# A change to a kernel

A Trainium2 kernel in raw Bass. Each change is traced through the code before it is run; then its result is given, and at the end why.

## The kernel

This version passes the check below. Parts that the changes do not touch are left out, as marked.

~~~python
from contextlib import ExitStack
import concourse.bass as bass
from concourse import mybir
F32 = mybir.dt.float32
I32 = mybir.dt.int32
BF16 = mybir.dt.bfloat16
F32R = mybir.dt.float32r
ACT = mybir.ActivationFunctionType
ALU = mybir.AluOpType
AX = mybir.AxisListType
P = 128
B, S, D = 8, 512, 256
C = D // P
TB = S // P
R = B * TB
Q = 32
J = P // Q
W = D // J
G = 8
NST = 64
HB = 64
NB = S // HB
RB = B * NB
CP = 8
NCH = P // CP
IT = S // G // 2
KP = P // IT
# ... lines 28 to 30 left out
CAP = int(-(-1.25 * B * S * K // NE))
CT = CAP // P
HALF = CAP // 2
DX = D + 2
XG = 2 * CT * DX
XGP = -(-XG // 8) * 8
EW = 2 * C * F + 3 * D
N = B * S
PIECES = NE
EPS = 1e-8
WARM = 8
GR = 2 * TB
NGR = R // GR
TURNS = [[(0, t, 6, t) for t in range(4)], [(1, t, 7, t) for t in range(4)], [(c, 4, 6, c) for c in range(2)]]
EARLY = 4
AHEAD = EARLY - 1
def build(nc, x_tok, x_steps, h0_gate, wx_d, wh_d, b_rec_d, pack_d,
          gate_w, gate_b, router_w, router_b, sh_gate, sh_up, sh_down, ex_gate, ex_up, ex_down,
          ident_d, tri_d, resets_d, iota_e_d, out):
    k_pad = nc.dram_tensor("k_pad", [D, 2 * HB], F32).ap()
    slots_in = nc.dram_tensor("slots_in", [NE * CAP, DX], F32).ap()
    with ExitStack() as ctx:
        def sb(name, shape, dt=F32):
            return ctx.enter_context(nc.sbuf_tensor(name, shape, dt))
        def sem(name):
            return ctx.enter_context(nc.semaphore(name))
# ... lines 57 to 65 stand in the diff
        lam = sb("lam", [P, P])
        gb = sb("gb", [P, 3, C])
        rw = sb("rw", [P, C, Q])
        rb = sb("rb", [P, NE])
        ident = sb("ident", [P, P])
        tri = sb("tri", [P, 2, P])
        resets = sb("resets", [P, NE, GR + 1])
        iota_e = sb("iota_e", [P, NE])
        zero = sb("zero", [P, 512])
        sw_hi = sb("sw_hi", [P, EW], F32R)
        spare = sb("spare", [P, 512])
        share = sb("share", [P, 2, CT])
        dest = sb("dest", [P, 2, CT], I32)
        xst = sb("xst", [P, 2, C, G, B])
        ones = spare[0:1, 0:G * B]
        shared = ExitStack()
        wx = shared.enter_context(nc.sbuf_tensor("wx", [P, C, D], F32))
        wh = shared.enter_context(nc.sbuf_tensor("wh", [P, C, D], F32))
        gw = shared.enter_context(nc.sbuf_tensor("gw", [P, 3, C, D], F32))
        big = shared.enter_context(nc.sbuf_tensor("big", [P, R * D], F32))
        uT = big[:, :].rearrange("p (n k t b) -> p n k t b", n=NB, k=C, b=B)
        hidT = big[:, :].rearrange("p (c r t) -> p c r t", c=C, t=P)
        tok = shared.enter_context(nc.sbuf_tensor("tok", [P, R * DX], F32))
        u_tok = tok[:, 0:R * D].rearrange("p (c r) -> p c r", r=RB)
        hid_tok = tok[:, :].rearrange("p (r d) -> p r d", d=DX)
        hring = tok[:, 7168:7168 + 2 * G * C * B].rearrange("p (n k b) -> p n k b", n=2 * G, k=C)
        mid = shared.enter_context(nc.sbuf_tensor("mid", [P, R * D], F32))
        x1T = mid[:, :].rearrange("p (c r t) -> p c r t", c=C, t=P)
        blank = mid[:, 0:CT * DX].rearrange("p (t d) -> p t d", t=CT)
        arena = shared.enter_context(nc.sbuf_tensor("arena", [P, 11776], F32))
        def part(at, shape):
# ... lines 97 to 99 left out
            v = arena[:, at:at + n]
# ... lines 101 to 107 left out
        tz = mid[:, :].rearrange("p (c t) -> p c t", t=HB)
        qd = part(0, [P, HB])
        pw = part(8192, [2, CP, NST])
        xc = part(9216, [2, CP, RB])
        d0 = part(10240, [2, CP, RB])
        kq = part(11264, [KP, HB])
        ksb = part(11520, [HB])
        cblk = part(11584, [KP, C * KP])
        gbuf = part(0, [2 * C, 4, 512])
        scratch = [tok[:, (R - GR) * DX:]] * (NGR - 1) + [arena[:, 4096:8192]]
        rt = [w[:, 0:14 * GR * NE].rearrange("p (m n) -> p m n", m=14) for w in scratch]
        sm = [w[:, 14 * GR * NE:14 * GR * NE + 16 * GR].rearrange("p (m n) -> p m n", m=16) for w in scratch]
        idx = arena[:, 11280:11280 + K * R].bitcast(I32).rearrange("p (k r) -> p k r", k=K)
        wt = part(11344, [2, R])
# ... lines 122 to 124 left out
        def in_mid(at):
            return mid[:, at:at + 512]
# ... lines 127 to 131 left out
        sact3 = [mid[:, at:at + 1536].rearrange("p (f t) -> p f t", f=3) for at in (0, 1536, 3072, 5632)]
        xg = mid[:, 0:XG].rearrange("p (z t d) -> p z t d", z=2, t=CT)
        esil = mid[:, 5144:5784].rearrange("p (z t) -> p z t", z=2)
        eprod = mid[:, 5784:6424].rearrange("p (z t) -> p z t", z=2)
        yo = arena[:, 0:2560].rearrange("p (z t d) -> p z t d", z=2, t=CT)
        ew = arena[:, 2560:2560 + 2 * EW].rearrange("p (z w) -> p z w", z=2)
        home = out[0:N, :].rearrange("(p r) d -> p r d", r=R)
# ... lines 139 to 144 left out
        place("weights_rest", [P, OLD - EW + R * D + R * DX + 2584], F32)
# ... lines 146 to 149 left out
        place("mid_end", [P, R * D - 6424 - 3 * 512], F32)
# ... lines 151 to 163 left out
        place("big_rest", [P, R * D - 9 * CAP - EW], F32)
        ew_hi = place("ew_hi", [P, 2, EW])
        ew_lo0 = place("ew_lo0", [P, EW])
        place("tok_rest", [P, R * DX - 3 * EW], F32)
# ... lines 168 to 170 left out
        place("mid_rest", [P, R * D - XGP - 2 * C * CAP], F32)
# ... lines 172 to 176 left out
            return i - 1 + z, 1 - z
        def one_on(i, z):
            return i + z, 1 - z
        gate_of = lambda w: w[:, 0:C * F].rearrange("p (c f) -> p c f", c=C)
        up_of = lambda w: w[:, C * F:2 * C * F].rearrange("p (c f) -> p c f", c=C)
        down_of = lambda w: w[:, 2 * C * F:EW].rearrange("p (f d) -> p f d", f=3)
        swg, swu, swd = gate_of(sw), up_of(sw), down_of(sw)
        ps = ctx.enter_context(nc.psum_tensor("ps", [P, 8, 512], F32))
        names = """s_first s_const s_x s_ps0 s_zero s_dtm s_dta s_lam s_kq s_kqe s_kc s_qd s_kmm s_kev s_xdone s_hist
            s_utr s_uev s_uea s_sz s_pa s_pe s_d0 s_tz s_tmm s_xc s_qmm s_x1 s_c s_out
            s_x1tr s_x1ev s_fmm s_cmm s_fi s_sa s_ic s_ln s_dif s_ex s_hid s_htr s_hev s_hadd s_lg s_z s_e s_cnt s_rank s_idx s_wt
            s_sw s_swhi s_swlo s_gu s_shhi s_shlo s_sahi s_salo s_smm s_ssil s_sact s_sdn s_sacc s_sc s_zf
            s_blank s_rows s_dest s_xtr s_xhi s_xev s_whg s_wlg s_whd s_wld s_emm s_esil s_eact s_ehi s_elo s_edn s_eev""".split()
        sems = {n: sem(n) for n in names}
        (s_first, s_const, s_x, s_ps0, s_zero, s_dtm, s_dta, s_lam, s_kq, s_kqe, s_kc, s_qd, s_kmm, s_kev, s_xdone, s_hist,
         s_utr, s_uev, s_uea, s_sz, s_pa, s_pe, s_d0, s_tz, s_tmm, s_xc, s_qmm, s_x1, s_c, s_out,
         s_x1tr, s_x1ev, s_fmm, s_cmm, s_fi, s_sa, s_ic, s_ln, s_dif, s_ex, s_hid, s_htr, s_hev, s_hadd, s_lg, s_z, s_e, s_cnt, s_rank, s_idx, s_wt,
         s_sw, s_swhi, s_swlo, s_gu, s_shhi, s_shlo, s_sahi, s_salo, s_smm, s_ssil, s_sact, s_sdn, s_sacc, s_sc, s_zf,
         s_blank, s_rows, s_dest, s_xtr, s_xhi, s_xev, s_whg, s_wlg, s_whd, s_wld, s_emm, s_esil, s_eact, s_ehi, s_elo, s_edn, s_eev) = [sems[n] for n in names]
        s_xs = [sem("s_xs0"), sem("s_xs1")]
        s_kst = sem("s_kst")
# ... lines 198 to 203 stand in the diff
        s_yst = [sem("s_yst0"), sem("s_yst1")]
        s_ewg = [sem("s_ewg0"), sem("s_ewg1")]
# ... lines 206 to 211 stand in the diff
        FIRST_LOADED, LOADED, LATE = 16 * len(first), 16, 16 * len(late)
        NT = 2 * C
        LATER = (2, 3, 5, 7)
        NIN = 3 * (C + 1)
        SLOTS = NB
        INPUTS = {1: (0, 1), 2: (1, 3), 3: (3, 4), 4: (4, 6), 5: (6, 7), 6: (7, NIN)}
        def gate_bank(t, q):
            return (2 * t) % 6 + q if q < 2 else 2 + t
        def shared_banks(nf):
            if nf < 3 * AHEAD:
                return ((0, 1), (4, 5), (4, 5))[nf % 3]
            return nf % 2, 2 + nf % 2
        def sums_at(bank, t, o):
            if o == 0:
                at = B * (G // 2 * (t % 2) + t // 2)
                return ps[:, bank, at:at + B]
            return ps[:, LATER[2 * bank + t % 2], B * (t // 2):B * (t // 2) + B]
        def columns(j, o):
            return slice(P * o + Q * j, P * o + Q * j + Q)
        def u_out(engine, copy, half, done):
            for n in range(half, 2 * NB, 2):
                tb, bq = n // 2, n % 2
                engine.wait_ge(s_utr, n + 1)
                copy(u_tok.rearrange("p c (b t) -> p c b t", t=NB)[:, :, 4 * bq:4 * bq + 4, tb],
                     ps[:, 2 + n % 4, :].rearrange("p (b c) -> p c b", b=4)).then_inc(done, 1)
        @block.sync
        def _(sp):
# ... lines 239 to 243 left out
            sp.dma_start(k_pad[:, 0:HB].rearrange("(c p) t -> p c t", p=P), zero[:, 0:C * HB].rearrange("p (c t) -> p c t", c=C)).then_inc(s_kst, 16)
            sp.wait_ge(s_kst, 16)
            kv = k_pad[:, HB:2 * HB].rearrange("(k i c) t -> k i c t", k=C, c=KP)
# ... lines 247 to 249 left out
            def kernel_home(i):
                sp.wait_ge(s_kev, i + 1)
                for k in range(C):
                    sp.dma_start(kv[k, bass.ds(i, 1)].rearrange("o c t -> (o c) t"), ksb[KP * k:KP * k + KP]).then_inc(s_kst, 16)
            sp.wait_ge(s_blank, 1)
            with sp.Fori(0, PIECES) as i:
                ahead(i, 0)
                sp.dma_start(xtok[:, bass.ds(i * (R // PIECES), R // PIECES)], x_tok[:, bass.ds(i * (R // PIECES), R // PIECES)]).then_inc(s_x, 16)
# ... lines 258 to 265 left out
            kt = [bass.AP(k_pad.tensor, 2 * HB * P * k + 1, [[1, HB], [2 * HB, P], [1, HB]]) for k in range(C)]
            def toeplitz(m):
                for k in range(C):
                    sp.dma_start(tz[HB * k:HB * k + HB, bass.ds(m * CP, CP)], kt[k][:, bass.ds(m * CP, CP)]).then_inc(s_tz, 16)
            sp.wait_ge(s_zf, 16 * NE)
            with sp.Fori(PIECES + 1, IT) as i:
# ... lines 272 to 276 left out
            sp.wait_ge(s_kst, 16 * C * IT + 16)
            for k in range(C):
                sp.dma_start(tz[HB * k:HB * k + HB, P - CP:P], kt[k][:, P - CP:P]).then_inc(s_slot_tz[k], 16)
# ... lines 280 to 282 left out
            for m in range(2, NCH):
                sp.wait_ge(s_own, m - 1)
                sp.dma_start(tz[:, CP * (m % 2):CP * (m % 2) + CP], tz[:, CP * m:CP * m + CP]).then_inc(s_slot_tz[m % 2], 16)
# ... lines 286 to 306 left out
            sp.wait_ge(s_sc, 16 * R * K)
            sp.wait_ge(s_sdn, 2)
            for z in range(2):
                inputs(z, z)
            for b in range(B - 2, B):
                first_sum(b)
            with sp.Fori(0, NE // 2 - 1) as i:
                for z in range(2):
                    sp.wait_ge(s_wlg, 2 * i + z + 1)
                    gate_up_weights(z, 2 * i + z + 2)
                    sp.wait_ge(s_xtr, 6 * i + 3 * z + 3)
                    sp.wait_ge(s_dest, 2 * i + z + 1)
                    inputs(z, 2 * i + z + 2)
                    sp.wait_ge(s_wld, 2 * i + z + 1)
                    down_weights(z, 2 * i + z + 2)
            for z in range(2):
                sp.wait_ge(s_yst[z], 8 * CT * NE)
            sp.wait_ge(s_out, 16 * B)
        @block.gpsimd
        def _(pool):
            pool.memset(zero[:], 0.0).then_inc(s_zero, 1)
            pool.memset(blank, 0.0).then_inc(s_rows, 1)
            def kernel_args(i):
# ... lines 330 to 348 stand in the diff
            zeros = zero[:, 0:C * G * B].rearrange("p (k t b) -> p k t b", k=C, b=B)
            def keep(tb, i, half):
                group = hring[:, G * half:G * half + G][:, ::-1].rearrange("p t k b -> p k t b")
                pool.wait_ge(s_zero, 1)
                pool.wait_ge(s_h[0], 2 * G * i + G * half + G + 1)
                pool.wait_ge(s_h[1], 2 * G * i + G * half + G + 1)
                pool.tensor_tensor(uT[:, tb, :, bass.ds(i * (-2 * G) + (HB * (tb + 1) - G - G * half), G), :], group, zeros, ALU.add).then_inc(s_hist, 1)
            for tb in range(NB):
                with pool.Fori(IT // NB * tb, IT // NB * (tb + 1)) as i:
                    keep(tb, i, 0)
                    pool.wait_ge(s_zero, 1)
                    pool.wait_ge(s_kmm, i + 1)
                    pool.wait_ge(s_qd, i + 1)
                    kernel_args(i + 1)
                    keep(tb, i, 1)
            for m in range(2, NCH):
                pool.wait_ge(s_zero, 1)
                pool.wait_ge(s_tmm, m - 1)
                power_args(m)
                pool.wait_ge(s_xc, m)
                block_decays(m)
            pool.wait_ge(s_zf, 16 * NE)
            for g in range(NGR):
                rows = slice(GR * g, GR * (g + 1))
                pool.wait_ge(s_hev, 4 * g + 4)
                pool.wait_ge(s_wt, g + 1)
                pool.tensor_copy(hid_tok[:, rows, D], rows_to[:, rows])
                for k in range(K):
                    if k >= 1:
                        pool.wait_ge(s_sc, 16 * GR * (K * g + k))
                    pool.tensor_copy(hid_tok[:, rows, D + 1], wt[:, k, rows]).then_inc(s_rows, 1)
# ... lines 380 to 383 left out
            def rows_of(i, z):
                pool.wait_ge(s_xg[z], 16 * i + 16)
                if i > 0:
                    pool.wait_ge(s_yst[z], 16 * CT * i)
# ... lines 388 to 390 left out
            def results_home(i, z):
                pool.wait_ge(s_dest, 2 * i + z + 1)
                if i + z > 0:
                    pool.wait_ge(s_yst[1 - z], 16 * CT * (i + z))
                for t in range(CT):
                    pool.wait_ge(s_eev, 10 * i + 5 * z + t + 1)
                    pool.wait_ge(s_zero, 1)
                    pool.indirect_dma_start(out=out[:, :], out_offset=bass.IndirectOffsetOnAxis(ap=dest[:, z, t:t + 1], axis=0),
                                            in_=yo[:, z, t], in_offset=None, bounds_check=N + CAP - 1, oob_is_err=True, compute_op=ALU.add).then_inc(s_yst[z], 16)
# ... lines 400 to 407 left out
        def _(pe):
            pe.wait_ge(s_zero, 1)
            zero16 = zero[:].bitcast(BF16)
            def keep_up(columns):
                nc.tensor.matmul(ps[:, 6, 0:columns], zero16[:, 0:P], zero16[:, 0:columns], start=True, stop=True)
            def keep_groups_up(columns):
                for j in range(J):
                    nc.tensor.matmul(ps[Q * j:Q * j + Q, 6, 0:columns], zero16[:, 0:Q], zero16[:, 0:columns], start=True, stop=True, tile_position=(0, Q * j))
            def kernel_sums():
                for c in range(KP):
                    last = nc.tensor.matmul(ps[0:C * KP, 4, 0:HB], cblk[:, c], kq[:, c], start=c == 0, stop=c == KP - 1, skip_group_check=True, tile_position=(0, 0))
                last.then_inc(s_kmm, 1)
            def inputs_summed(bank, n):
                part, c = n // (C + 1), n % (C + 1) - 1
                o, at = ((0, slice(0, G)), (1, slice(0, G // 2)), (1, slice(G // 2, G)))[part]
                to = (bank, LATER[2 * bank], LATER[2 * bank + 1])[part]
                cols = B * (at.stop - at.start)
                for j in range(J):
                    if c < 0:
                        w, v = brow[0:1, columns(j, o)], ones[:, 0:cols]
                    else:
                        w, v = wx[:, c, columns(j, o)], xst[:, bank, c, at].rearrange("p t b -> p (t b)")
                    last = nc.tensor.matmul(ps[Q * j:Q * j + Q, to, 0:cols], w, v, start=c < 0, stop=c == C - 1,
                                            skip_group_check=True, tile_position=(0, Q * j))
                return last
            def state_product(bank, t, o, k, groups):
                n = bank * G + t
                for j in groups:
                    last = nc.tensor.matmul(sums_at(bank, t, o)[Q * j:Q * j + Q], wh[:, k, columns(j, o)], hring[:, (n - 1) % (2 * G), k],
                                            start=False, stop=k == C - 1, skip_group_check=True, tile_position=(0, Q * j))
# ... lines 438 to 464 left out
                    if n == G - 1:
                        pe.wait_ge(s_ps0, 1)
                        pe.wait_ge(s_kqe, i + 1)
                        pe.wait_ge(s_kc, i + 1)
                        kernel_sums()
            pe.wait_ge(s_state, 16)
            with pe.Fori(0, IT) as i:
                for bank in range(2):
                    steps(i, bank)
            pe.wait_ge(s_hist, 2 * IT + 2)
            pe.wait_ge(s_kev, IT)
            pe.wait_ge(s_late, LATE)
            for n in range(2 * NB):
                tb, bq = n // 2, n % 2
                if n >= 4:
                    pe.wait_ge((s_uev, s_uea)[n % 2], (n - 4) // 2 + 1)
                for b in range(4):
                    last = nc.tensor.transpose(ps[:, 2 + n % 4, b * P:(b + 1) * P], uT[:, tb].rearrange("p k t b -> p (k t) b")[:, :, 4 * bq + b], ident[:])
                last.then_inc(s_utr, 1)
            def rows_of_half(k):
                return slice(HB * k, HB * k + HB)
# ... lines 486 to 494 stand in the diff
            def own_block(z):
                for c in range(CP):
                    for k in range(C):
                        for odd in range(2):
# ... lines 499 to 513 stand in the diff
            pe.wait_ge(s_pe, 1)
            block_states(0)
            pe.wait_ge(s_tz, 16 * C * (NCH - 1))
            pe.wait_ge(s_qd, IT)
            with pe.Fori(0, NCH // 2) as i:
                for z in range(2):
# ... lines 520 to 536 stand in the diff
                        pe.wait_ge(*((s_hev, 3), (s_idx, 1))[c])
                    elif b >= 1:
                        pe.wait_ge(s_x1ev, 2 * (b - 1) + c + 1)
                    for tb in range(TB):
                        last = nc.tensor.transpose(ps[:, 6 + c, tb * P:(tb + 1) * P], xtok[:, 4 * b + tb, c * P:(c + 1) * P], ident[:])
                    last.then_inc(s_x1tr, 1)
            def hid_turned(b):
                pe.wait_ge(s_hid, 2 * b + 2)
                for c in range(C):
                    if b % 2 == 1:
                        pe.wait_ge(s_hev, 2 * (b - 1) + c + 1)
                    elif c == 0:
                        pe.wait_ge(s_z, b // 2 + 1)
                    elif b + 5 < B:
                        pe.wait_ge(s_x1ev, 2 * (b + 5) + 2)
                    else:
                        pe.wait_ge(s_idx, b // 2)
                    for tb in range(TB):
                        last = nc.tensor.transpose(ps[:, 6 + c, tb * P:(tb + 1) * P], hidT[:, c, 4 * b + tb, :], ident[:])
                    last.then_inc(s_htr, 1)
            def logits(g):
                if 2 * g + 5 < B:
# ... lines 559 to 562 left out
                for c in range(C):
                    for j in range(J):
                        last = nc.tensor.matmul(ps[Q * j:Q * j + Q, 6, 0:GR * Q].rearrange("p (r q) -> p r q", q=Q), rw[:, c],
                                                hidT[:, c, GR * g:GR * g + GR, Q * j:Q * j + Q], start=c == 0, stop=c == C - 1,
                                                skip_group_check=True, tile_position=(0, Q * j))
# ... lines 568 to 627 left out
            def inputs_turned(i, z, units):
                pe.wait_ge(s_xg[z], 16 * i + 16)
                for u in units:
                    if u == 2:
                        pe.wait_ge(s_xev, 6 * i + 3 * z + 1)
                    for c, t, bank, at in TURNS[u]:
                        last = nc.tensor.transpose(ps[:, bank, at * P:(at + 1) * P], xg[:, z, t, c * P:(c + 1) * P], ident[:])
# ... lines 635 to 709 left out
            def down(i, z, first, turn=None):
                pe.wait_ge(s_wld, 2 * i + z + 1)
                for t in range(CT):
# ... lines 713 to 738 left out
            inputs_turned(0, 0, (0, 1))
            shared_gate_up(B - 1, 2)
            shared_down(B - 2, (0, 0))
            gate_up(0, 0, True)
            shared_down(B - 1)
            for z in range(2):
                expert(0, z, z == 0, z == 1, True)
            with pe.Fori(1, NE // 2 - 1) as i:
                for z in range(2):
                    expert(i, z, False, False, True)
            expert(NE // 2 - 1, 0, False, False, True)
            gate_up(NE // 2 - 1, 1, False, range(4))
            down(NE // 2 - 1, 0, False)
            gate_up(NE // 2 - 1, 1, False, range(4, 6))
            down(NE // 2 - 1, 1, False)
        @block.scalar
        def _(act):
            act.dma_start(pack[:], pack_d).then_inc(s_const, 16)
            act.dma_start(wh[:], wh_d).then_inc(s_state, 16)
            act.preload_act_table(ACT.Tanh)
            act.wait_ge(s_const, LOADED)
# ... lines 760 to 765 stand in the diff
                for n in range(2 * G):
                    if n % G == 0:
                        act.wait_ge(s_hist, 2 * i + n // G + 1)
                    for o in range(C):
                        act.wait_ge(s_sum[o], 2 * G * i + n + 1)
                        nc.scalar.activation(hring[:, n, o], sums_at(n // G, n % G, o), ACT.Tanh).then_inc(s_h[o], 1)
                    if n in (2, 3):
                        if n == 2:
                            act.wait_ge(s_kq, i + 1)
                        half = kq[:, KP // 2 * (n - 2):KP // 2 * (n - 1)]
                        last = nc.scalar.activation(half, half, ACT.Exp)
                        if n == 3:
                            last.then_inc(s_kqe, 1)
            with act.Fori(0, IT) as i:
                steps(i)
            def powers(m):
                act.wait_ge(s_pa, m + 1)
                nc.scalar.activation(pw[:, m % 2], pw[:, m % 2], ACT.Exp, scale=consts[:, 4:5]).then_inc(s_pe, 2 if m == NCH - 1 else 1)
            def steps_to_slot(m):
                act.wait_ge(s_own, m - 1)
                to = CP * (m % 2)
                nc.scalar.activation(u_tok[:, to:to + CP], u_tok[:, CP * m:CP * m + CP], ACT.Copy).then_inc(s_uea, 1)
            def decays_to_slot(m):
                act.wait_ge(s_qmm, m - 1)
                to = CP * (m % 2)
                nc.scalar.activation(qd[:, to:to + CP], qd[:, CP * m:CP * m + CP], ACT.Copy).then_inc(s_uea, 2 if m == NCH - 1 else 1)
            powers(0)
            u_out(act, lambda to, v: nc.scalar.activation(to, v, ACT.Copy), 1, s_uea)
            powers(1)
            act.wait_ge(s_uev, NB)
            act.wait_ge(s_qd, IT)
# ... lines 797 to 813 left out
            def logarithms(n):
                t = n % NT
                act.wait_ge(s_sa, n + 1)
                nc.scalar.activation(gbuf[:, t, 0], gbuf[:, t, 0], ACT.Ln, bias=consts[:, 6:7])
                nc.scalar.activation(gbuf[:, t, 2], gbuf[:, t, 2], ACT.Ln, bias=consts[:, 5:6]).then_inc(s_ln, 1)
            def exponentials(n):
                t = n % NT
                act.wait_ge(s_dif, n + 1)
                nc.scalar.activation(gbuf[:, t, 2], gbuf[:, t, 2], ACT.Exp).then_inc(s_ex, 1)
                total = gbuf[:, t, 3, 0:1]
                nc.scalar.activation(gbuf[:, t, 0, 0:S - 1], gbuf[:, t, 3, 1:S], ACT.Exp, scale=-1.0, bias=total)
                nc.scalar.activation(gbuf[:, t, 0, S - 1:S], total, ACT.Exp).then_inc(s_ex, 1)
# ... lines 826 to 830 left out
            def route_exponentials(g):
                act.wait_ge(s_z, g + 1)
                nc.scalar.activation(rt[g][:, 2], rt[g][:, 1], ACT.Exp).then_inc(s_e, 1)
# ... lines 834 to 876 left out
            def gate_up_hi(i, z, part):
                if part == 0:
                    act.wait_ge(s_ewg[z], 32 * i + 32)
                at = (gate_of, up_of)[part]
                last = nc.scalar.activation(at(ew_hi[:, z]), at(ew[:, z]), ACT.Copy)
# ... lines 882 to 888 left out
            def inputs_hi(i, z, units):
                for u in units:
                    act.wait_ge(s_xtr, 6 * i + 3 * z + u + 1)
                    c, t, bank, at = TURNS[u][0]
# ... lines 893 to 895 left out
                    else:
                        ins = nc.scalar.activation(xgT_hi[:, :, t * P:(t + 1) * P], ps[:, bank, at * P:(at + n) * P].rearrange("p (c t) -> p c t", c=C), ACT.Copy)
                    ins.then_inc(s_xhi, 1)
            def results_out(i, z, wait, turn=None):
                act.wait_ge(s_dest, 2 * i + z + 1)
                for t in range(CT):
                    act.wait_ge(s_edn, 10 * i + 5 * z + t + 1)
                    if wait and t == 0:
                        act.wait_ge(s_yst[z], 16 * CT * i)
# ... lines 905 to 958 left out
            for b in range(EARLY, B):
                for f in range(3):
# ... lines 961 to 968 left out
                    elif f == 0:
                        act.wait_ge(s_sc, 16 * R * K)
# ... lines 971 to 987 left out
        def _(dve):
# ... lines 989 to 995 left out
            nc.vector.memset(xc[:], 0.0).then_inc(s_hist, 2)
            dve.wait_ge(s_const, LOADED)
            for k in range(C):
                nc.vector.tensor_copy(hring[:, 2 * G - 1, k], h0r[:, k]).then_inc(s_h[k], 1)
            nc.vector.memset(spare[:, G * B:2 * G * B], 0.0).then_inc(s_x1, 2)
            dve.wait_ge(s_dtm, 3)
            nc.vector.tensor_tensor(dta_q[:], dt_q, a_q.to_broadcast([P, P + KP]), ALU.mult).then_inc(s_dta, 1)
            def kernel_states(i):
                c = c_q[:, bass.ds(KP * i, KP)]
                nc.vector.tensor_tensor(cblk, c.unsqueeze(2).to_broadcast([P, KP, C * KP]), masks, ALU.mult).then_inc(s_kc, 1)
            def decays_out(i):
                dve.wait_ge(s_kqe, i + 1)
                c = c_q[:, bass.ds(KP * i, KP)]
                nc.vector.tensor_tensor(qd[:, bass.ds(KP * i, KP)], kq, c.unsqueeze(2).to_broadcast([P, KP, HB]), ALU.mult).then_inc(s_qd, 1)
            def kernel_out(i):
                dve.wait_ge(s_kmm, i + 1)
                dve.wait_ge(s_kst, 16 * C * i + 16)
                rows = slice(0, C * KP)
                nc.vector.tensor_scalar(ksb[rows, 1:HB], ps[rows, 4, 1:HB], 1.0, None, ALU.mult)
                nc.vector.tensor_tensor(ksb[rows, 0:1], ps[rows, 4, 0:1], d_k[rows, bass.ds(i, 1)], ALU.add).then_inc(s_kev, 1)
            with dve.Fori(0, IT) as i:
                kernel_states(i)
                decays_out(i)
# ... lines 1019 to 1025 stand in the diff
                dve.wait_ge(s_d0, m + 1)
# ... lines 1027 to 1033 stand in the diff
                xv = xtok[:].rearrange("p r (k c) -> p k r c", k=C)[:, :, :, CP * m:CP * m + CP]
                nc.vector.tensor_tensor(xv, ps[:, at:at + 2, 0:R * CP].rearrange("p k (r c) -> p k r c", c=CP), xv, ALU.add).then_inc(s_x1, 1)
            dve.wait_ge(s_x, 16 * PIECES)
            for m in range(NCH + 1):
                if m < NCH:
                    carry(m)
                if m >= 1:
                    add_x(m - 1)
            zeros = zero[:]
            def gate_sums(n):
                t = n % NT
                dve.wait_ge(s_fi, 2 * n + 2)
                link(nc.vector.tensor_tensor(gbuf[:, t, 2], gbuf[:, t, 0], gbuf[:, t, 1], ALU.add))
                nc.vector.scalar_tensor_tensor(gbuf[:, t, 0], gbuf[:, t, 2], EPS, gbuf[:, t, 0], ALU.mult, ALU.add).then_inc(s_sa, 1)
            def input_parts(n):
                t, z = n % NT, n % C
                dve.wait_ge(s_cmm, n + 1)
                nc.vector.scalar_tensor_tensor(gbuf[:, t, 1], ps[:, gate_bank(t, 2), :], gb[:, 2, z:z + 1], gbuf[:, t, 1], ALU.add, ALU.mult).then_inc(s_ic, 1)
            def log_sums(n):
                t = n % NT
                v = lambda m: gbuf[:, t, m]
                dve.wait_ge(s_ln, n + 1)
                link(nc.vector.tensor_tensor_scan(v(3)[:, ::-1], v(0)[:, ::-1], v(2)[:, ::-1], 0.0, ALU.add, ALU.subtract))
                nc.vector.tensor_tensor(v(2), v(3), v(2), ALU.subtract).then_inc(s_dif, 1)
            def hidden(n):
# ... lines 1059 to 1062 left out
                link(nc.vector.tensor_tensor(v(2), v(1), v(2), ALU.mult))
                link(nc.vector.tensor_tensor_scan(v(2), v(2), zeros, 0.0, ALU.add, ALU.add))
                dve.wait_ge(s_ex, 2 * n + 2)
                nc.vector.scalar_tensor_tensor(hidT[:, z, 4 * b:4 * b + 4, :].rearrange("p r t -> p (r t)"), v(0), h0g[:, z, b:b + 1], v(2), ALU.mult, ALU.add).then_inc(s_hid, 1)
            def route_logits(g):
# ... lines 1068 to 1070 left out
                link(nc.vector.transpose(turned, ps[:, 6, 0:GR * Q]))
                link(nc.vector.tensor_tensor(v(0), turned.rearrange("p (r e) -> p r e", e=Q)[:, :, 0:NE], rb[:].unsqueeze(1).to_broadcast([P, GR, NE]), ALU.add))
                link(nc.vector.tensor_reduce(sm[g][:, 0], v(0), AX.X, ALU.max))
                nc.vector.tensor_tensor(v(1), v(0), sm[g][:, 0].unsqueeze(2).to_broadcast([P, GR, NE]), ALU.subtract).then_inc(s_z, 1)
            def route_choice(g):
                v = lambda m: rt[g][:, m].rearrange("p (r e) -> p r e", e=NE)
                row = lambda m: sm[g][:, m]
                wide = lambda m: sm[g][:, m].unsqueeze(2).to_broadcast([P, GR, NE])
                each = lambda a: a.unsqueeze(1).to_broadcast([P, GR, NE])
                dve.wait_ge(s_e, g + 1)
                nc.vector.tensor_reduce(row(1), v(2), AX.X, ALU.add)
                link(nc.vector.scalar_tensor_tensor(v(3), v(1), 0.0, each(iota_e[:]), ALU.is_equal, ALU.mult))
                link(nc.vector.tensor_reduce(row(5), v(3), AX.X, ALU.max))
                link(nc.vector.tensor_tensor(v(4), each(iota_e[:]), wide(5), ALU.is_equal))
                link(nc.vector.scalar_tensor_tensor(v(6), v(4), -4.0, v(2), ALU.mult, ALU.add))
                link(nc.vector.tensor_reduce(row(4), v(6), AX.X, ALU.max))
                link(nc.vector.tensor_tensor(v(3), v(6), wide(4), ALU.is_equal))
                link(nc.vector.tensor_tensor(v(3), v(3), each(iota_e[:]), ALU.mult))
                link(nc.vector.tensor_reduce(row(6), v(3), AX.X, ALU.max))
                link(nc.vector.tensor_tensor(v(5), each(iota_e[:]), wide(6), ALU.is_equal))
                nc.vector.tensor_tensor(v(9), v(4), v(5), ALU.add).then_inc(s_cnt, 1)
            def route_slots(g):
# ... lines 1093 to 1095 left out
                rows = slice(GR * g, GR * (g + 1))
                link(nc.vector.scalar_tensor_tensor(row(11), row(1), 1e-9, row(4), ALU.mult, ALU.add))
                link(nc.vector.tensor_scalar(row(11), row(11), 1.0, None, ALU.add))
# ... lines 1099 to 1103 left out
                link(nc.vector.tensor_tensor(row(13), row(4), row(12), ALU.mult))
                dve.wait_ge(s_rank, g + 1)
                link(nc.vector.tensor_copy(totals[:, :, 1:GR + 1], ps[:, 7, GR * NE:2 * GR * NE].rearrange("p (r e) -> p e r", e=NE)))
                link(nc.vector.tensor_tensor_scan(running.rearrange("p e r -> p (e r)"), resets[:].rearrange("p e r -> p (e r)"), totals.rearrange("p e r -> p (e r)"), 0.0, ALU.mult, ALU.add))
                link(nc.vector.tensor_tensor(v(3), ps[:, 7, 0:GR * NE].rearrange("p (r e) -> p r e", e=NE), running[:, :, 1:GR + 1].rearrange("p e r -> p r e"), ALU.add))
                link(nc.vector.tensor_tensor(rt[g][:, 10:10 + K], rt[g][:, 4:4 + K], rt[g][:, 3].unsqueeze(1).to_broadcast([P, K, GR * NE]), ALU.mult))
                link(nc.vector.tensor_reduce(both(7), rt[g][:, 10:10 + K].rearrange("p k (r e) -> p k r e", e=NE), AX.X, ALU.add))
                nc.vector.tensor_scalar(both(9), both(7), float(CAP), None, ALU.is_lt)
                link(nc.vector.tensor_scalar(both(14), both(7), float(CAP - 1), float(NE * CAP), ALU.min, ALU.add))
                nc.vector.scalar_tensor_tensor(both(14), both(5), -float(CAP), both(14), ALU.mult, ALU.add)
                link(nc.vector.tensor_scalar(both(7), both(9), -float(2 * NE * CAP), float(2 * NE * CAP), ALU.mult, ALU.add))
                nc.vector.tensor_tensor(idx[:, 0:K, rows], both(7), both(14), ALU.add).then_inc(s_idx, 1)
                nc.vector.tensor_tensor(wt[:, 0:K, rows], both(12), both(9), ALU.mult).then_inc(s_wt, 1)
            def ahead_products(b):
                for f, (f0, fw) in enumerate(FT):
                    dve.wait_ge(s_ssil, 3 * b + f + 1)
                    nc.vector.tensor_tensor(sact3[b][0:fw, f], gate_raw[b][f][0:fw], up_raw[b][f][0:fw], ALU.mult).then_inc(s_sact, 1)
            def shared_product(nf):
                f, fw = nf % 3, FT[nf % 3][1]
                to = ssil[nf % 2][0:fw] if nf >= 3 * EARLY else sact3[AHEAD][0:fw, f]
                dve.wait_ge(s_ssil, nf + 1)
                nc.vector.tensor_tensor(to, ssil[nf % 2][0:fw], ps[0:fw, shared_banks(nf)[1], :], ALU.mult).then_inc(s_sact, 1)
            def shared_sum(b):
# ... lines 1127 to 1129 left out
                for q in range(2):
                    last = nc.vector.tensor_tensor(xtok[:, 4 * b + 2 * q:4 * b + 2 * q + 2, :], ps[:, 4 + q, :].rearrange("p (r d) -> p r d", r=2), xtok[:, 4 * b + 2 * q:4 * b + 2 * q + 2, :], ALU.add)
# ... lines 1132 to 1135 left out
            def add_hidden(b):
# ... lines 1137 to 1139 left out
                rows = slice(TB * b, TB * (b + 1))
                nc.vector.tensor_tensor(xtok[:, rows], xtok[:, rows], hid_tok[:, rows, 0:D], ALU.add).then_inc(s_hadd, 1)
# ... lines 1142 to 1185 left out
            def gate_up_lo(i, z, part):
                if part == 0:
                    dve.wait_ge(s_whg, 2 * i + z + 1)
                at = (gate_of, up_of)[part]
                last = nc.vector.tensor_tensor(at(ew_lo[z]), at(ew[:, z]), at(ew_hi[:, z]).bitcast(F32), ALU.subtract)
# ... lines 1191 to 1195 left out
            def inputs_lo(i, z, units):
                for u in units:
                    tiles = TURNS[u]
                    dve.wait_ge(s_xhi, 6 * i + 3 * z + u + 1)
                    c, t, bank, at = tiles[0]
# ... lines 1201 to 1203 left out
                    else:
                        ins = nc.vector.tensor_tensor(xgT_lo[:, :, t * P:(t + 1) * P], ps[:, bank, at * P:(at + n) * P].rearrange("p (c t) -> p c t", c=C),
                                                      xgT_hi[:, :, t * P:(t + 1) * P].bitcast(F32), ALU.subtract)
                    ins.then_inc(s_xev, 1)
            def expert(i, z, first, more, last=False):
                def product_lo(m):
# ... lines 1210 to 1212 left out
                    at = slice(hf * HALF, (hf + 1) * HALF)
                    nc.vector.tensor_tensor(eact_lo[z][0:fw, f, at], eprod[0:fw, m % 2], eact_hi[z][0:fw, f, at].bitcast(F32), ALU.subtract).then_inc(s_elo, 1)
                for m in range(6):
# ... lines 1216 to 1222 left out
                    nc.vector.tensor_tensor(eprod[0:fw, m % 2], esil[0:fw, m % 2], ps[0:fw, 2 + m % 2, 0:HALF], ALU.mult).then_inc(s_eact, 1)
# ... lines 1224 to 1257 left out
                for z in range(2):
                    expert(i, z, False, True)
            for z in range(2):
                expert(NE // 2 - 1, z, False, z == 0, z == 1)
def kernel(x, cond_1024, L0_cond_Wx, L0_cond_Wh, L0_cond_b, L0_attn_A_log, L0_attn_D, L0_attn_C_re, L0_attn_C_im,
           L0_attn_log_dt, L0_cond2_W_f, L0_cond2_b_f, L0_cond2_W_i, L0_cond2_b_i, L0_cond2_W_h, L0_cond2_b_h,
           L0_ffn_router_w, L0_ffn_router_b, L0_ffn_w_gate, L0_ffn_w_up, L0_ffn_w_down, L0_ffn_sw_gate,
           L0_ffn_sw_up, L0_ffn_sw_down):
    import numpy as np
    import concourse.bacc as bacc
    from concourse.bass_utils import run_bass_kernel_spmd
    f32 = np.float32
    def rows(w):
        return np.asarray(w).reshape(C, P, -1).transpose(1, 0, 2)
    def down(w):
        w = np.asarray(w)
        w = np.concatenate([w, np.zeros((3 * P - F, D), f32)])
        return w.reshape(3, P, D).transpose(1, 0, 2)
    x = np.asarray(x)
    cond = np.asarray(cond_1024)
    a_log, c_re, dt = np.asarray(L0_attn_A_log), np.asarray(L0_attn_C_re), np.asarray(L0_attn_log_dt)
    half = np.arange(P) // HB
# ... lines 1280 to 1287 stand in the diff
    consts[:, 5] = EPS
    consts[:, 6] = EPS * EPS
    resets = np.ones((P, NE, GR + 1), f32)
# ... lines 1291 to 1298 stand in the diff
        "x_tok": x.reshape(B, TB, P, D).transpose(2, 0, 1, 3).reshape(P, R, D),
        "x_steps": np.concatenate([steps, np.zeros((2, P, C, G, B), f32)]),
        "h0_gate": rows(cond.T),
        "wx": rows(L0_cond_Wx),
        "wh": rows(L0_cond_Wh),
        "b_rec": np.asarray(L0_cond_b)[None],
        "pack": np.concatenate([np.reshape(v, (P, -1)) for v in pack], 1),
        "gate_w": np.stack([rows(np.asarray(w).T) for w in (L0_cond2_W_f, L0_cond2_W_i, L0_cond2_W_h)], 1),
        "gate_b": np.stack([np.asarray(v).reshape(C, P).T for v in (L0_cond2_b_f, L0_cond2_b_i, L0_cond2_b_h)], 1),
        "router_w": np.concatenate([rows(L0_ffn_router_w), np.zeros((P, C, Q - NE), f32)], 2),
        "router_b": np.broadcast_to(np.asarray(L0_ffn_router_b), (P, NE)),
        "sh_gate": rows(L0_ffn_sw_gate),
        "sh_up": rows(L0_ffn_sw_up),
        "sh_down": down(L0_ffn_sw_down),
        "ex_gate": np.stack([rows(w) for w in np.asarray(L0_ffn_w_gate)]),
        "ex_up": np.stack([rows(w) for w in np.asarray(L0_ffn_w_up)]),
        "ex_down": np.stack([down(w) for w in np.asarray(L0_ffn_w_down)]),
        "ident": np.eye(P, dtype=f32),
        "tri": tri,
        "resets": resets,
        "iota_e": np.broadcast_to(iota_e, (P, NE)),
    }
    arrays = {"in_" + n: np.ascontiguousarray(a) for n, a in arrays.items()}
    nc = bacc.Bacc("TRN2", target_bir_lowering=False, num_devices=1)
    args = [nc.dram_tensor(n, a.shape, mybir.dt.from_np(a.dtype), kind="ExternalInput").ap() for n, a in arrays.items()]
# ... lines 1324 to 1326 left out
    return got[0:N].reshape(P, B, TB, D).transpose(1, 2, 0, 3).reshape(B, S, D)
~~~

## The check

Each version is built for the chip and then run in the instruction-level simulator with its race detector on. The run must end, and the outputs must be finite and agree with the reference within bounds. A version can fail by a data race, a semaphore race, a deadlock, NaN or inf, wrong values, a read of memory that it has not written, or a refusal by the build. The simulator fills memory that was never written with NaN and refuses most reads of bytes that still belong to an earlier tile.

## Change 1, to the kernel above

~~~diff
--- before.py
+++ after.py
@@ -57,9 +57,9 @@
         xtok = sb("xtok", [P, R, D])
         brow = sb("brow", [1, D])
         h0g = sb("h0g", [P, C, B])
-        sizes = (C * B, NST, 1, P + KP, P, IT, KP * C * KP, 8, HB, RB, R + CT)
+        sizes = (C * B, NST, 1, P + KP, P, P, IT, KP * C * KP, 8, HB, RB, R + CT)
         pack = sb("pack", [P, sum(sizes)])
-        h0r, a_bc, a_q, dt_q, c_q, d_k, masks, consts, iota_t, resets_t, rows_to = [pack[:, sum(sizes[:n]):sum(sizes[:n + 1])] for n in range(len(sizes))]
+        h0r, a_bc, a_q, dt_q, dt_s, c_q, d_k, masks, consts, iota_t, resets_t, rows_to = [pack[:, sum(sizes[:n]):sum(sizes[:n + 1])] for n in range(len(sizes))]
         h0r = h0r.rearrange("p (c b) -> p c b", c=C)
         masks = masks.rearrange("p (c n) -> p c n", c=KP)
         dta_q = sb("dta_q", [P, P + KP])
@@ -198,6 +198,7 @@
         s_state = sem("s_state")
         s_late = sem("s_late")
         s_own = sem("s_own")
+        s_half = sem("s_half")
         s_slot_tz = [sem("s_slot_tz0"), sem("s_slot_tz1")]
         s_sum = [sem("s_sum0"), sem("s_sum1")]
         s_h = [sem("s_h0"), sem("s_h1")]
@@ -206,6 +207,11 @@
         s_ewd = [sem("s_ewd0"), sem("s_ewd1")]
         s_xg = [sem("s_xg0"), sem("s_xg1")]
         block = ctx.enter_context(nc.Block())
+        psf = ps[:, :, :].rearrange("p n t -> p (n t)")
+        def states_at(z):
+            return psf[:, 512 * 6 * z + 256:512 * 6 * z + 768]
+        def place_of(c):
+            return CP // 2 * (c % 2) + c // 2
         first = ((wx, wx_d), (brow, b_rec_d))
         late = ((ident, ident_d), (tri, tri_d), (h0g, h0_gate), (gw, gate_w), (gb, gate_b), (rw, router_w), (rb, router_b),
                 (resets, resets_d), (iota_e, iota_e_d))
@@ -330,19 +336,19 @@
                 d = dta_q[:, bass.ds(KP * i, KP)]
                 pool.tensor_tensor(kq, d.unsqueeze(2).to_broadcast([P, KP, HB]), iota_t.unsqueeze(1).to_broadcast([P, KP, HB]), ALU.mult).then_inc(s_kq, 1)
             def power_args(m):
-                pool.tensor_tensor(pw[:, m % 2], dt_q[:, CP * m:CP * m + CP].unsqueeze(2).to_broadcast([P, CP, NST]),
+                pool.tensor_tensor(pw[:, m % 2], dt_s[:, CP * m:CP * m + CP].unsqueeze(2).to_broadcast([P, CP, NST]),
                                    a_bc.unsqueeze(1).to_broadcast([P, CP, NST]), ALU.mult).then_inc(s_pa, 1)
             pool.wait_ge(s_const, LOADED)
             pool.wait_ge(s_rows, 1)
             pool.tensor_copy(blank[:, :, D], rows_to[:, R:R + CT]).then_inc(s_blank, 1)
             pool.wait_ge(s_dta, 1)
             kernel_args(0)
-            pool.wait_ge(s_dtm, 3)
+            pool.wait_ge(s_dtm, 4)
             for m in range(2):
                 power_args(m)
             def block_decays(m):
-                pool.tensor_tensor(d0[:, m % 2], lam[:, CP * m:CP * m + CP].unsqueeze(2).to_broadcast([P, CP, RB]),
-                                   resets_t.unsqueeze(1).to_broadcast([P, CP, RB]), ALU.mult).then_inc(s_d0, 1)
+                pool.tensor_tensor(d0[:, m % 2].rearrange("p (e c) r -> p e c r", e=2), lam[:, CP * m:CP * m + CP].rearrange("p (c e) -> p e c", e=2).unsqueeze(3).to_broadcast([P, 2, CP // 2, RB]),
+                                   resets_t.unsqueeze(1).unsqueeze(1).to_broadcast([P, 2, CP // 2, RB]), ALU.mult).then_inc(s_d0, 1)
             pool.wait_ge(s_lam, 1)
             for m in range(2):
                 block_decays(m)
@@ -486,9 +492,10 @@
             def block_states(z):
                 for c in range(CP):
                     for k in range(C):
-                        to = ps[rows_of_half(k), z, RB * c:RB * c + RB].rearrange("p (b t) -> p b t", t=NB)[:, :, 1:NB]
+                        h, at = k ^ c % 2, RB * place_of(c)
+                        to = states_at(z)[rows_of_half(h), at:at + RB].rearrange("p (b t) -> p b t", t=NB)[:, :, 1:NB]
                         last = nc.tensor.matmul(to, pw[rows_of_half(k), z, c], u_tok[rows_of_half(k), CP * z + c].rearrange("p (b t) -> p b t", t=NB)[:, :, 0:NB - 1],
-                                                start=True, stop=True, skip_group_check=True, tile_position=(HB * k, HB * k))
+                                                start=True, stop=True, skip_group_check=True, tile_position=(HB * k, HB * h))
                 last.then_inc(s_tmm, 1)
             def to_tokens(z, c, k, odd):
                 return ps[rows_of_half(odd), 2 + 2 * z + k, 0:R * CP].rearrange("p (r c) -> p r c", c=CP)[:, :, c]
@@ -499,15 +506,16 @@
                             last = nc.tensor.matmul(to_tokens(z, c, k, odd), tz[rows_of_half(k), CP * z + c], u_tok[rows_of_half(k), CP * z + c].rearrange("p (r e) -> p r e", e=2)[:, :, odd],
                                                     start=c == 0, stop=False, skip_group_check=True, tile_position=(HB * k, HB * odd))
                 last.then_inc(s_own, 1)
-            def carried(z):
-                for c in range(CP):
-                    for k in range(C):
+            def carried(z, crossed):
+                for c in range(crossed, CP, 2):
+                    for h in range(C):
                         for odd in range(2):
-                            last = nc.tensor.matmul(to_tokens(z, c, k, odd), qd[rows_of_half(k), CP * z + c], xc[rows_of_half(k), z, c].rearrange("p (r e) -> p r e", e=2)[:, :, odd],
-                                                    start=False, stop=True, skip_group_check=True, tile_position=(HB * k, HB * odd))
-                last.then_inc(s_qmm, 1)
-            def stand():
-                nc.tensor.matmul(ps[0:Q, 6, 0:B], zero16[:, 0:Q], zero16[:, 0:B], start=True, stop=True, tile_position=(0, 0))
+                            last = nc.tensor.matmul(to_tokens(z, c, h ^ crossed, odd), qd[rows_of_half(h), CP * z + c], xc[rows_of_half(h), z, place_of(c)].rearrange("p (r e) -> p r e", e=2)[:, :, odd],
+                                                    start=False, stop=True, skip_group_check=True, tile_position=(HB * h, HB * odd))
+                last.then_inc((s_half, s_qmm)[crossed], 1)
+            def stand(z):
+                at = R * CP
+                nc.tensor.matmul(ps[0:Q, 2 + 2 * z, at:at + B], zero16[:, 0:Q], zero16[:, 0:B], start=False, stop=False, skip_group_check=True, tile_position=(0, 0))
             pe.wait_ge(s_uev, NB)
             pe.wait_ge(s_uea, SLOTS)
             pe.wait_ge(s_xc, 1)
@@ -520,17 +528,17 @@
                     m = 2 * i + z
                     pe.wait_ge(s_x1, m + 1)
                     pe.wait_ge(s_slot_tz[z], 16 * i + 16)
-                    stand()
+                    stand(z)
                     own_block(z)
+                    pe.wait_ge(s_xc, m + 2)
                     pe.wait_ge(s_pe, m + 2)
-                    pe.wait_ge(s_xc, m + 1)
                     pe.wait_ge(s_uea, 2 * m + SLOTS - 1)
-                    stand()
+                    stand(z)
+                    carried(z, 0)
                     block_states(1 - z)
-                    pe.wait_ge(s_xc, m + 2)
-                    pe.wait_ge(s_uea, 2 * m + SLOTS - 2)
-                    stand()
-                    carried(z)
+                    pe.wait_ge(s_half, m + 1)
+                    stand(z)
+                    carried(z, 1)
             def x1_turned(b):
                 for c in range(C):
                     if b == 6:
@@ -760,6 +768,7 @@
             nc.scalar.activation(a_bc[:], a_bc[:], ACT.Exp).then_inc(s_dtm, 1)
             nc.scalar.activation(a_q[:], a_q[:], ACT.Exp).then_inc(s_dtm, 1)
             nc.scalar.activation(dt_q[:], dt_q[:], ACT.Exp).then_inc(s_dtm, 1)
+            nc.scalar.activation(dt_s[:], dt_s[:], ACT.Exp).then_inc(s_dtm, 1)
             act.wait_ge(s_dta, 1)
             nc.scalar.activation(lam[:], dta_q[:, 0:P], ACT.Exp, scale=-float(HB)).then_inc(s_lam, 1)
             def steps(i):
@@ -1019,7 +1028,9 @@
                 kernel_out(i)
             for o in range(C):
                 dve.wait_ge(s_h[o], S + 1)
-            nc.vector.memset(ps[:, 0:2].rearrange("p n (c t) -> p (n c) t", t=NB)[:, :, 0], 0.0).then_inc(s_xc, 1)
+            nc.vector.memset(ps[:, 0:2].rearrange("p n (c t) -> p (n c) t", t=NB)[:, :, 0], 0.0)
+            dve.wait_ge(s_utr, 1)
+            nc.vector.memset(ps[:, 6:8].rearrange("p n (c t) -> p (n c) t", t=NB)[:, :, 0], 0.0).then_inc(s_xc, 1)
             u_out(dve, lambda to, v: nc.vector.tensor_copy(to, v), 0, s_uev)
             def carry(m):
                 dve.wait_ge(s_tmm, m + 1)
@@ -1027,7 +1038,7 @@
                 if m >= 2:
                     dve.wait_ge(s_qmm, m - 1)
                 z = m % 2
-                nc.vector.tensor_tensor_scan(xc[:, z].rearrange("p c r -> p (c r)"), d0[:, z].rearrange("p c r -> p (c r)"), ps[:, z, :], 0.0, ALU.mult, ALU.add).then_inc(s_xc, 1)
+                nc.vector.tensor_tensor_scan(xc[:, z].rearrange("p c r -> p (c r)"), d0[:, z].rearrange("p c r -> p (c r)"), states_at(z), 0.0, ALU.mult, ALU.add).then_inc(s_xc, 1)
             def add_x(m):
                 dve.wait_ge(s_qmm, m + 1)
                 at = 2 + 2 * (m % 2)
@@ -1280,8 +1291,12 @@
     d_k = np.zeros((P, IT), f32)
     d_k[:C * KP] = np.asarray(L0_attn_D).reshape(C, IT, KP).transpose(0, 2, 1).reshape(C * KP, IT)
     masks = np.zeros((P, KP, C, KP), f32)
-    masks[:, np.arange(KP), :, np.arange(KP)] = (half[:, None] == np.arange(C))[None]
+    masks[:, np.arange(KP), :, np.arange(KP)] = (half ^ np.arange(KP)[:, None] % 2)[:, :, None] == np.arange(C)
     over = np.zeros((P, KP), f32)
+    def crossed(v):
+        w = v.reshape(C, P, -1).copy()
+        w[:, 1::2] = w[::-1, 1::2]
+        return w
     steps = x.reshape(B, S // G, G // 2, 2, C, P).transpose(1, 5, 4, 3, 2, 0).reshape(S // G, P, C, G, B)
     consts = np.zeros((P, 8), f32)
     consts[:, 4] = -(np.arange(P) % HB + 1)
@@ -1291,8 +1306,8 @@
     resets[:, :, 0] = 0
     iota_e = (NE - np.arange(NE)).astype(f32)
     tri = np.stack([np.triu(np.ones((P, P)), 1) - 1, np.ones((P, P))], 1).astype(f32)
-    pack = (rows(cond.T), np.broadcast_to(a_log, (P, NST)), np.tile(a_log, C), np.concatenate([np.repeat(dt.reshape(C, P), HB, 0), over], 1),
-            c_re.reshape(C, P, NST).transpose(0, 2, 1), d_k, masks, consts, np.broadcast_to(-np.arange(HB, dtype=f32), (P, HB)),
+    pack = (rows(cond.T), np.broadcast_to(a_log, (P, NST)), np.tile(a_log, C), np.concatenate([np.repeat(crossed(dt)[:, :, 0], HB, 0), over], 1), np.repeat(dt.reshape(C, P), HB, 0),
+            crossed(c_re).transpose(0, 2, 1), d_k, masks, consts, np.broadcast_to(-np.arange(HB, dtype=f32), (P, HB)),
             np.broadcast_to((np.arange(RB) % NB > 0).astype(f32), (P, RB)),
             np.concatenate([np.arange(N, dtype=f32).reshape(P, R), N + np.arange(CAP, dtype=f32).reshape(P, CT)], 1))
     arrays = {
~~~

### Trace

1. The diff in order:
- `sizes`/`pack` gain `dt_s`, 128 columns (512 B per partition).
- New semaphore `s_half`.
- `states_at(z)` becomes `psf[:, 256:768]` or `psf[:, 3328:3840]`. `place_of(c)` puts even c at 0..3 and odd c at 4..7.
- GpSimd `power_args` reads `dt_s` and waits `s_dtm` 4. `block_decays` writes d0 in place order.
- TensorE: `block_states` writes banks 0/1 or 6/7. `carried` is split by parity. `stand(z)` moves from bank 6 to bank 2+2z. The waits of the loop are reordered.
- ScalarE: one more Exp. VectorE: a second memset on banks 6 and 7, and the scan reads `states_at(z)`.
- Host: `masks`, dt and c_re are crossed.

2. Host layout. For odd channels `crossed` swaps the two halves; numpy buffers the overlapping assignment `w[:, 1::2] = w[::-1, 1::2]`. `crossed(dt)[:, :, 0]` is (2,128), repeated to (128,128), and `over` appends 4 columns, so P+KP holds. `dt_s` is (128,128). The order of `pack` matches `sizes`.

3. Masks. The separated advanced indices give a target of shape (KP, P, C). `half ^ (arange(KP)[:,None] % 2)` is (4,128), and the comparison makes it (4,128,2). KP = 128/32 = 4 is even, so the parity of c within a piece is the channel's parity. Output row (k, c) takes the partitions whose half^parity = k, which hold channel group k. `d_k` and `ksb` rows stay right.

4. Does every consumer of the old `dt_q` want the crossed or the plain form? `dta_q`, hence `lam`, `kq` and `qd`, has (half, state) partitions: crossed, as is `c_q`. `pw` has (group, time) partitions as the contraction: plain, from `dt_s`. `dt_s` gets its Exp as the fourth `s_dtm` increment, and GpSimd waits for 4. VectorE's wait of 3 covers a_bc, a_q and dt_q, issued in that order on a strict FIFO engine.

5. d0. Output place is e*4+c', and lam is viewed as channel 2c'+e, which matches `place_of`. There are three free dims, as in the GpSimd `keep` add. `resets_t` is zero at each t=0, so the scan restarts at every 8-block, whatever the order of channels.

6. `block_states`, c=0: bank 0, columns 256..319; k=0 goes to partitions 0-63 and k=1 to 64-127. c=1: place 4, flat 512..575, so bank 1, columns 0..63; k=0 goes to 64-127 and k=1 to 0-63. c=7: flat 704..767. No matmul straddles a bank. Can two row tiles meet in one bank × quadrant? In the even bank row tile k always writes half k; in the odd bank, half 1-k. Each bank × quadrant therefore has one row tile, which satisfies the Trainium skill's PSUM page on different row tiles colliding. Slot 1 gives the same in banks 6 and 7.

7. The t=0 columns are not written by the matmuls. The memsets cover all multiples of 8 in banks 0,1 and 6,7. Bank 6 held keep-warm matmuls and bank 7 recurrence sums. `dve.wait_ge(s_utr, 1)` comes from a transpose after all `steps`, and matmuls complete in program order; the tanh reads of bank 7 end by `s_h` S+1. No printed TensorE write to 6 or 7 falls between then and `s_xc` 1. The transposes need nothing from VectorE after this point, so the wait cannot cycle.

8. Does `stand` harm sums now that it lies in bank 2+2z? It writes columns 256..263 (R*CP = 256), quadrant 0, with `start=False`. It clears no bits, and sums occupy 0..255. If its bits are set it adds zero to finite transpose results. `add_x` reads `0:R*CP` only. The first stand of a trip follows `s_x1` m+1, which is memset 2 plus add_x(m-2): m=0 passes at 2, m=2 needs add_x(0). For m=0 and 1, banks 2 and 4 were drained by `s_uev` NB.

9. Accumulation. Own-block c=0 has start=True once per bank and half; c=1..7 overwrite cleared columns; both `carried` calls add. Uncrossed: h writes bank 2+2z+h, the same row tile as `own_block`. Crossed: h writes bank 2+2z+(1-h), a different row tile. The suspicion is an overlap with the uncrossed products, and `pe.wait_ge(s_half, m + 1)` closes it: the increment sits on the last uncrossed matmul, which finishes after all its predecessors. The third stand spans all 128 rows, so it overlaps the rows of both tiles that follow rather than being a disjoint row tile.

10. Semaphores by hand, with `s_uea` starting at 8 from `u_out`. m=0: `s_xc` 2 is carry(0), `s_pe` 2 is powers(1), and `s_uea` 7 is already met. m=2: `s_xc` 4 is carry(2), fed by `s_tmm` 3 from trip 1; carry(2) waits `s_qmm` 1, and add_x(0) is earlier on VectorE. `s_uea` 11 means the slot copy of steps 3, which needs `s_own` 2. m=15: `s_xc` 17 = 1+16; `s_pe` 17 because the last power adds 2; `s_uea` 37 = 8+2*14+1. The ScalarE loop order is not printed, but these totals agree. No printed wait needs an increment from later in its own trip.

11. Buffer reuse. `block_states(1-z)` overwrites states read by carry(m-1), which `s_xc` m+2 covers. xc slot z is rewritten by carry(m+2) after `s_qmm` m+1, now on the crossed part, which completes last. d0 is rewritten after `s_xc` m, that is carry(m-2). qd slots wait on `s_qmm`. The final dummy `block_states(0)` runs after carry(15) and writes banks 0 and 1, ahead of later matmuls on the same engine. Banks 6 and 7 are free by `s_xc` 17 before the x1 transposes.

12. Space. Shared floats: 512+512+1536+8192+8256+8192+11776 = 38976. The rest: xtok 8192, brow 256, pack about 706, zero and spare 1024, xst 256, `sw_hi` at most 2304 (three row chunks), and small tensors near 930, about 13670. In total near 210,600 B, against about 208 KiB, so it fits even with padding. The placements after the shared region are left out.

13. Weighing: no fault found. The riskiest new access is the crossed `carried` into banks just written by the other row tile, closed by the `s_half` wait; next is the bank 6/7 memset, closed by `s_utr`. The forecast is that the version passes.

Verdict before the run: it passes the check (chance of passing: 82 in 100).

### Result

The version passed the check. It also gave the right result on a Trainium2 chip.

## Why change 1 passed

A near version failed with a data race:

~~~text
PsumBankConflict: PSUM bank conflict (core 0): PE WRITE(ps) and the earlier PE WRITE(ps) both use PSUM bank 3, partitions 0-31, and nothing orders them: the earlier instruction is PE instruction #12717 and engine PE is only synchronized with PE instructions through #12668. PSUM collision: two Tensor Engine matmuls from different row tiles (stationary operands at SBUF partitions 64 and 0, tiling mode 64x64) write the same PSUM bank quadrant (partitions 0-63 and 0-63) without ordering. The PE array runs different row tiles of one tiling mode concurrently; on trn2 this is NRT error 1004 (PSUM_COLLISION) at 4 or more fp32 columns per matmul and silently wrong sums at 1-2 columns.
[cut]
~~~

From that version to this one:

~~~diff
--- before.py
+++ after.py
@@ -199,4 +199,5 @@
         s_late = sem("s_late")
         s_own = sem("s_own")
+        s_half = sem("s_half")
         s_slot_tz = [sem("s_slot_tz0"), sem("s_slot_tz1")]
         s_sum = [sem("s_sum0"), sem("s_sum1")]
@@ -512,6 +513,5 @@
                             last = nc.tensor.matmul(to_tokens(z, c, h ^ crossed, odd), qd[rows_of_half(h), CP * z + c], xc[rows_of_half(h), z, place_of(c)].rearrange("p (r e) -> p r e", e=2)[:, :, odd],
                                                     start=False, stop=True, skip_group_check=True, tile_position=(HB * h, HB * odd))
-                if crossed:
-                    last.then_inc(s_qmm, 1)
+                last.then_inc((s_half, s_qmm)[crossed], 1)
             def stand(z):
                 at = R * CP
@@ -537,4 +537,6 @@
                     carried(z, 0)
                     block_states(1 - z)
+                    pe.wait_ge(s_half, m + 1)
+                    stand(z)
                     carried(z, 1)
             def x1_turned(b):
~~~

The riskiest place is the crossed half of `carried`. `to_tokens(z, c, h ^ crossed, odd)` puts products of row tile h into bank 2+2z+(1-h). In that same bank and half, `carried(z, 0)` has just written from the other row tile.

The near version lacks `s_half` and has no wait between `carried(z, 0)` and `carried(z, 1)`. Its message names bank 3, partitions 0-31, with stationary operands at partitions 64 and 0. For z = 0 the uncrossed h = 1 products (row tile 64) go to bank 3, and so do the crossed h = 0 products (row tile 0). The pair is likely one of each; the k = 1 products of `own_block` also go to bank 3 from row tile 64, and the message does not name source lines. `block_states(1 - z)` between them did not order them.

The rule comes from the message and the Trainium skill's PSUM page: different row tiles may not access one bank at once, and software must order them. Here `last.then_inc((s_half, s_qmm)[crossed], 1)` marks the last uncrossed matmul, and `pe.wait_ge(s_half, m + 1)` holds the crossed ones until it completes. Matmuls complete in program order, by the TensorE page, so all uncrossed products are then done. `stand(z)` came in with the wait; the wait without it was not run.

The trace in hindsight. The forecast was right. Step 9 decided it: it found the two row tiles sharing a bank and closed the doubt with `s_half`, the lines the near version lacks.

Step 7 is false where it says "The transposes need nothing from VectorE after this point". The six groups n = 4, 6, ..., 14 wait on `s_uev`, which `u_out(dve, ...)` raises after the memset. There is still no cycle, because `s_utr` 1 comes from n = 0, which has no such wait.

Step 10 rested partly on the unprinted ScalarE loop order, and step 12 on estimates of sizes not printed. The simulator pass settles the order and space doubts for the simulator and build; the right result on the chip is separate evidence for that run.

To carry over. When a change makes matmuls of one row tile accumulate into a PSUM bank and quadrant that another row tile has just written, check for a semaphore wait on the earlier tile's last matmul, since TensorE program order alone does not separate row tiles.
